# A change to a kernel

A Trainium2 kernel in Tile for eight cores. Each change is traced through the code before it is run; then its result is given, and at the end why.

## The inputs

From the reference program:

~~~python
kernel_name = 'mk_flamingo_gated_d1_seqx_r4_7ec5dc'
~~~

The reference program's inputs, by name, type and shape, before any split over the cores:

~~~text
x: bfloat16 [32, 112, 256]
ctx_512: bfloat16 [32, 375, 128]
g_xattn: bfloat16 [1]
g_ffn: bfloat16 [1]
L0_xattn_Wq: bfloat16 [256, 256]
L0_xattn_bq: bfloat16 [256]
L0_xattn_Wk: bfloat16 [128, 256]
L0_xattn_bk: bfloat16 [256]
L0_xattn_Wv: bfloat16 [128, 256]
L0_xattn_bv: bfloat16 [256]
L0_xattn_Wo: bfloat16 [256, 256]
L0_xattn_bo: bfloat16 [256]
L0_ffn_Wg: bfloat16 [256, 8]
L0_ffn_W1: bfloat16 [8, 256, 1024]
L0_ffn_b1: bfloat16 [8, 1024]
L0_ffn_W2: bfloat16 [8, 1024, 256]
L0_ffn_b2: bfloat16 [8, 256]
~~~

## The kernel

This version passes the check below.

~~~python
import numpy as np
import ml_dtypes
import concourse.bass as bass
from concourse import mybir
dt = mybir.dt
AF = mybir.ActivationFunctionType
ALU = mybir.AluOpType
AX = mybir.AxisListType
BF, F32 = dt.bfloat16, dt.float32
ALL = ("core_a", "core_b", "hbm")
NB, LQ, LK, DM, DI, NH, DK = 4, 112, 375, 256, 128, 16, 16
KC = 125
NTOK, CAP, FF = 3584, 896, 1024
ROUNDS = 5
BIG = 8192.0
def input_shard_spec():
    return {
        "x": (ALL, None, None),
        "ctx_512": (ALL, None, None),
        "L0_ffn_W1": (ALL, None, None),
        "L0_ffn_b1": (ALL, None),
        "L0_ffn_W2": (ALL, None, None),
        "L0_ffn_b2": (ALL, None),
    }
def _tables():
    p = np.arange(128)
    bf = np.zeros((128, 704), np.float32)
    bf[:, 0:128] = np.eye(128)
    bf[:, 128:256] = np.arange(128)[None, :]
    bf[:, 256:384] = 1.0
    lt = (p[:, None] % 16 == 0) & (p[:, None] // 16 < p[None, :] // 16)
    bf[:, 384:512] = lt
    rowid = np.zeros((128, 32), np.int64)
    for b in range(4):
        for r in range(8):
            rowid[:, b * 8 + r] = r * 448 + np.minimum(p, 111) * 4 + b
    bf[:, 512:544] = rowid // 64
    bf[:, 544:576] = rowid % 64
    bf[:, 576:592] = (p[:, None] % 16) == np.arange(16)[None, :]
    bf[:, 592:599] = np.arange(7)[None, :]
    f = np.zeros((128, 160), np.float32)
    f[:, 0:128] = np.eye(128)
    f[:, 128] = (p // 16) % 2 == 0
    f[:, 129] = (p // 16) % 2 == 1
    f[:, 130] = 224.0 * (p // 16) + BIG - 1.0
    for k in range(ROUNDS):
        f[:, 132 + k] = 2.0 / 17.0 ** (k + 1)
        f[:, 140 + k] = (p % 16 + 1) * 2.0 / 17.0 ** (k + 1)
    for m in range(4):
        bf[:, 608 + m] = (p // 16) % 4 == m
    return bf.astype(ml_dtypes.bfloat16), f
def kernel(tc, ins, outs):
    nc = tc.nc
    v, a, g, t, sp = nc.vector, nc.scalar, nc.gpsimd, nc.tensor, nc.sync
    tb_np, tf_np = _tables()
    tb_d = nc.inline_tensor(tb_np, name="tabb")
    tf_d = nc.inline_tensor(tf_np, name="tabf")
    Hall = nc.dram_tensor("h_all", [NTOK, DM], BF)
    Dd = nc.dram_tensor("d_own", [NTOK, DM], BF)
    Hv = Hall[:, :].rearrange("(r p b) f -> r p b f", r=8, p=LQ)
    Dv = Dd[:, :].rearrange("(s p b) f -> s p b f", s=8, p=LQ)
    RG = [list(range(8))]
    with tc.sbuf_pool(name="sb", bufs=1) as sb, tc.psum_pool(name="ps", bufs=1) as ps:
        def S(shape, dtype, name, bufs=1):
            return sb.tile(shape, dtype, name=name, tag=name, bufs=bufs)
        def W(shape, dtype, name):
            return ps.tile(shape, dtype, name=name, tag="w", bufs=3)
        def W2(shape, dtype, name):
            return ps.tile(shape, dtype, name=name, tag="po", bufs=1)
        x_sb = S([LQ, NB, DM], BF, "x_sb")
        ctx = S([KC, 12, DI], BF, "ctx")
        wk = S([128, DM], BF, "wk")
        wv = S([128, DM], BF, "wv")
        wq = S([128, 2, DM], BF, "wq")
        wo = S([128, 2, DM], BF, "wo")
        tb = S([128, 704], BF, "tb")
        tf = S([128, 160], F32, "tf")
        wg = S([128, 2, 8], BF, "wg")
        bqc = S([128, 2], BF, "bqc")
        bvc = S([128, 2], BF, "bvc")
        bor = S([1, DM], BF, "bor")
        gg = S([128, 2], BF, "gg")
        w1 = S([128, 2, FF], BF, "w1")
        w2 = S([128, 8, DM], BF, "w2")
        b1c = S([128, 8], BF, "b1c")
        b2r = S([1, DM], BF, "b2r")
        zt = S([128, 1792], BF, "zt")
        vpad = S([KC, 12, NH, 32], BF, "vpad")
        eps = S([LQ, 1], F32, "eps")
        half = S([LQ, 1], F32, "half")
        ctx_v = ins["ctx_512"][:, :, :].rearrange("b (c p) d -> p (b c) d", p=KC)
        x_v = ins["x"][:, :, :].rearrange("b p d -> p b d")
        sp.dma_start(x_sb[:, 0:1, :], x_v[:, 0:1, :])
        a.dma_start(ctx[:, 0:3, :], ctx_v[:, 0:3, :])
        sp.dma_start(tb[:, 0:128], tb_d[:, 0:128])
        a.dma_start(tb[:, 608:612], tb_d[:, 608:612])
        a.dma_start(wk[:], ins["L0_xattn_Wk"][:, :])
        a.dma_start(ctx[:, 3:12, :], ctx_v[:, 3:12, :])
        sp.dma_start(wq[:], ins["L0_xattn_Wq"][:, :].rearrange("(c p) n -> p c n", p=128))
        g.dma_start(bqc[:], ins["L0_xattn_bq"][:].rearrange("(c p) -> p c", p=128))
        sp.dma_start(tf[:], tf_d[:, :])
        sp.dma_start(x_sb[:, 1:4, :], x_v[:, 1:4, :])
        sp.dma_start(wv[:], ins["L0_xattn_Wv"][:, :])
        sp.dma_start(bvc[:], ins["L0_xattn_bv"][:].rearrange("(c p) -> p c", p=128))
        sp.dma_start(wo[:], ins["L0_xattn_Wo"][:, :].rearrange("(c p) n -> p c n", p=128))
        sp.dma_start(bor[:], ins["L0_xattn_bo"][:].rearrange("(o n) -> o n", o=1))
        sp.dma_start(gg[:, 0:1], ins["g_xattn"][:].rearrange("(o n) -> o n", o=1).broadcast_to([128, 1]))
        sp.dma_start(gg[:, 1:2], ins["g_ffn"][:].rearrange("(o n) -> o n", o=1).broadcast_to([128, 1]))
        sp.dma_start(tb[:, 128:608], tb_d[:, 128:608])
        sp.dma_start(wg[:], ins["L0_ffn_Wg"][:, :].rearrange("(c p) n -> p c n", p=128))
        ident, iota128 = tb[:, 0:128], tb[:, 128:256]
        onesm, ltri = tb[:, 256:384], tb[:, 384:512]
        thi, tlo = tb[:, 512:544], tb[:, 544:576]
        maskj, iota7 = tb[:, 576:592], tb[:, 592:599]
        identf = tf[:, 0:128]
        fin = S([LQ, NB, 8, DM], BF, "fin")
        L = S([128, NB, LQ], F32, "L")
        Lr = S([128, NB * LQ], F32, "Lr")
        Rcv = S([LQ, NB, 8, DM], BF, "Rcv")
        wu = S([128, 512], BF, "wu")
        v.memset(wu[:], 0.5)
        cm = tc.collective(replica_groups=RG, shared_outs=[Hall[:, :], Lr[:], Rcv[:], fin[:]], sems=13)
        with cm as cc:
            s_h, s_l, s_d, s_f = cc.sems[0:4], cc.sems[4], cc.sems[5:9], cc.sems[9:13]
            xn = S([LQ, NB, DM], BF, "xn")
            xnT = S([128, 2, NB, LQ], BF, "xnT")
            qp = S([128, 2, 4, NB, LQ], BF, "qp")
            q0 = S([128, 2, NB, LQ], BF, "q0")
            bq2 = S([128, 2], F32, "bq2")
            bqm = S([128, 4], F32, "bqm")
            msk = S([128, 4], F32, "msk")
            ctxT = S([128, 12, KC], BF, "ctxT")
            kT = S([128, 2, 12, KC], BF, "kT")
            x1 = S([LQ, NB, DM], F32, "x1")
            hrow = S([LQ, NB, DM], BF, "hrow")
            hT = S([128, 2, NB, LQ], BF, "hT")
            bo2 = S([1, DM], BF, "bo2")
            bo3 = S([LQ, DM], F32, "bo3")
            xb = S([LQ, NB, DM], F32, "xb")
            ones1 = onesm[0:1, 0:128]
            wgr = S([128, 2, 8, 16], BF, "wgr")
            tg = S([128, 2], F32, "tg")
            b12 = S([128, 8], F32, "b12")
            wgc = S([128, 2, 1], BF, "wgc")
            wgs = S([128, 1], BF, "wgs")
            rr = S([128, 1], F32, "rr")
            lo = S([128, 1], F32, "lo")
            stp = S([128, ROUNDS], F32, "stp")
            jst = S([128, ROUNDS], F32, "jst")
            def stats_v(src):
                st = S([LQ, 6], F32, "lnst", 4)
                mv = S([LQ, 2], F32, "lnmv", 4)
                v.bn_stats(st[:], src)
                v.bn_aggr(mv[:], st[:])
                return mv
            def stats_a(mv):
                rs = S([LQ, 1], F32, "lnrs", 4)
                a.activation(rs[:], mv[:, 1:2], AF.Ln, bias=eps[:])
                a.activation(rs[:], rs[:], AF.Exp, scale=-0.5)
                return mv, rs
            def stats_g(mv):
                rs = S([LQ, 1], F32, "lnrs", 4)
                g.tensor_scalar(rs[:], mv[:, 1:2], 1e-5, None, ALU.add)
                g.tensor_tensor(rs[:], rs[:], half[:], ALU.pow)
                return mv, rs
            def lnapply(eng, src, dst, mr):
                eng.tensor_scalar(dst, src, mr[0][:, 0:1], mr[1][:], ALU.subtract, ALU.mult)
            def x_tr(b):
                pt = W([128, 2, LQ], BF, "ptx")
                for c in range(2):
                    t.transpose(pt[:, c, :], xn[:, b, 128 * c : 128 * c + 128], ident[:LQ, :LQ])
                v.tensor_copy(xnT[:, :, b, :], pt[:])
            def q_mm(b0, b1, hh, eng):
                n = (b1 - b0) * LQ
                pq = W([128, n], F32, "pq")
                for c in range(2):
                    t.matmul(pq[:], wq[:, c, 128 * hh : 128 * hh + 128], xnT[:, c, b0:b1].rearrange("p b i -> p (b i)"), start=c == 0, stop=c == 1)
                dst = q0[:, hh, b0:b1].rearrange("p b i -> p (b i)")
                if eng is a:
                    a.activation(dst, pq[:], AF.Identity, bias=bq2[:, hh : hh + 1])
                else:
                    v.tensor_scalar(dst, pq[:], bq2[:, hh : hh + 1], None, ALU.add)
            def q_mask(b0, b1, hh, eng=g):
                n = b1 - b0
                eng.tensor_tensor(
                    qp[:, hh, :, b0:b1].rearrange("p m b i -> p m (b i)"),
                    q0[:, hh, b0:b1].rearrange("p b i -> p (b i)").unsqueeze(1).broadcast_to([128, 4, n * LQ]),
                    tb[:, 608:612].unsqueeze(2).broadcast_to([128, 4, n * LQ]),
                    ALU.mult,
                )
            def warm(k, n=256, late=False):
                wt = W([128, 512], F32, "wt") if late else ps.tile([128, 512], F32, name="wt", tag="st", bufs=2)
                for _ in range(k):
                    t.matmul(wt[:, 0:n], wu[:, 0:128], wu[:, 0:n], start=True, stop=True)
            def ctx_tr(b, eng):
                pt = W([128, 3, 128], BF, "ptc")
                for c in range(3):
                    t.transpose(pt[:, c, :KC], ctx[:, 3 * b + c, :], ident[:KC, :KC])
                if eng is a:
                    a.activation(ctxT[:, 3 * b : 3 * b + 3, :], pt[:, :, :KC], AF.Copy)
                else:
                    v.tensor_copy(ctxT[:, 3 * b : 3 * b + 3, :], pt[:, :, :KC])
            def k_proj(b, hh, eng):
                pk = W([128, 3 * KC], F32, "pk")
                t.matmul(pk[:], wk[:, 128 * hh : 128 * hh + 128], ctxT[:, 3 * b : 3 * b + 3, :].rearrange("p c k -> p (c k)"), start=True, stop=True)
                dst = kT[:, hh, 3 * b : 3 * b + 3, :].rearrange("p c k -> p (c k)")
                if eng is a:
                    a.activation(dst, pk[:], AF.Copy)
                else:
                    v.tensor_copy(dst, pk[:])
            def v_proj(b, c):
                pv = W([KC, DM], F32, "pv")
                t.matmul(pv[:], ctxT[:, 3 * b + c, :], wv[:], start=True, stop=True)
                v.tensor_copy(vpad[:, 3 * b + c, :, 0:DK], pv[:].rearrange("p (h d) -> p h d", h=NH))
            sts, pTs, pos_ = {}, {}, {}
            def scores(s):
                b, c, hh = s // 6, s % 6 // 2, s % 2
                st = ps.tile([KC, 2, 512], F32, name="st", tag="st", bufs=2)
                sts[s] = st
                for j in range(2):
                    r0 = 64 * j
                    t.matmul(
                        st[:, j, 0:448].rearrange("p (a i) -> p a i", a=4),
                        kT[r0 : r0 + 64, hh, 3 * b + c, :],
                        qp[r0 : r0 + 64, hh, :, b, :],
                        start=True,
                        stop=True,
                        tile_position=(r0, 0),
                    )
            def expo(s):
                pT = S([KC, 2, 448], BF, "pT", 4)
                pTs[s] = pT
                a.activation(pT[:], sts[s][:, :, 0:448], AF.Exp, scale=0.25)
            def pv_mm(s):
                b, c, hh = s // 6, s % 6 // 2, s % 2
                if s % 6 == 0:
                    pos_[b] = W2([128, 4, LQ], F32, "po")
                po = pos_[b]
                for jj in range(2):
                    G = 2 * hh + jj
                    for j in range(4):
                        t.matmul(
                            po[32 * j : 32 * j + 32, G, :],
                            vpad[:, 3 * b + c, 4 * G + j, :],
                            pTs[s][:, jj, 112 * j : 112 * j + 112],
                            start=s % 6 == 0 and jj == 0,
                            stop=s % 6 == 5 and jj == 1,
                            tile_position=(0, 32 * j),
                        )
            fs = {}
            def f_oT(b):
                oT = S([128, 4, LQ], BF, "oT", 2)
                v.tensor_copy(oT[:], pos_[b][:])
                fs[b, "oT"] = oT
            def f_at(b):
                oT = fs[b, "oT"]
                pn = W([LQ, 4, 4, 32], BF, "pn")
                for G in range(4):
                    t.transpose(pn[:, G].rearrange("p j d -> p (j d)"), oT[:, G, :], ident)
                rc = S([LQ, 16], F32, "rc", 2)
                pn2 = pn[:].rearrange("p g j d -> p (g j) d")
                v.reciprocal(rc[:], pn2[:, :, DK])
                at = S([LQ, NH, DK], BF, "at", 2)
                v.tensor_tensor(at[:], pn2[:, :, 0:DK], rc[:].unsqueeze(2).broadcast_to([LQ, NH, DK]), ALU.mult)
                fs[b, "at"] = at
            def f_aT(b):
                at = fs[b, "at"]
                pa = W([128, 2, LQ], BF, "pa")
                for c in range(2):
                    t.transpose(pa[:, c, :], at[:].rearrange("p h d -> p (h d)")[:, 128 * c : 128 * c + 128], ident[:LQ, :LQ])
                aT = S([128, 2, LQ], BF, "aT", 2)
                v.tensor_copy(aT[:], pa[:])
                fs[b, "aT"] = aT
            def f_x1(b):
                aT = fs[b, "aT"]
                py = W([LQ, DM], F32, "py")
                for c in range(2):
                    t.matmul(py[:], aT[:, c, :], wo[:, c, :], start=c == 0, stop=c == 1)
                v.scalar_tensor_tensor(x1[:, b, :], py[:], tg[:LQ, 0:1], xb[:, b, :], ALU.mult, ALU.add)
            def f_st(b):
                fs[b, "mv"] = stats_v(x1[:, b, :])
            def f_ln(b):
                mr = (stats_a if b >= NB - 2 else stats_g)(fs[b, "mv"])
                lnapply(v, x1[:, b, :], hrow[:, b, :], mr)
                i_h.append(cc.remote_dma_broadcast_einops(Hv[:, :, b], hrow[:, b], remote_sem=s_h[b], repeat="R p f -> S R p f", exact_deps=True))
            i_h = []
            def f_hT(b):
                ph = W([128, 2, LQ], BF, "ph")
                for c in range(2):
                    t.transpose(ph[:, c, :], hrow[:, b, 128 * c : 128 * c + 128], ident[:LQ, :LQ])
                v.tensor_copy(hT[:, :, b, :], ph[:])
            def f_L(b):
                pl = W([128, LQ], F32, "pl")
                for c in range(2):
                    t.matmul(pl[:], wgr[:, c].rearrange("p e j -> p (e j)"), hT[:, c, b, :], start=c == 0, stop=c == 1)
                v.tensor_copy(L[:, b, :], pl[:])
            def tg1():
                v.tensor_scalar(tg[:], gg[:], 2.0, 60.0, ALU.mult, ALU.min)
            def tg2():
                a.activation(tg[:], tg[:], AF.Exp)
                v.tensor_scalar(tg[:], tg[:], 1.0, None, ALU.add)
                v.reciprocal(tg[:], tg[:])
                g.tensor_scalar(tg[:], tg[:], -2.0, 1.0, ALU.mult, ALU.add)
            def bo2f():
                pb = W([1, DM], F32, "pb")
                for c in range(2):
                    t.matmul(pb[:], bvc[:, c : c + 1], wo[:, c, :], start=c == 0, stop=c == 1)
                v.tensor_tensor(bo2[:], pb[:], bor[:], ALU.add)
            def bo3f():
                pb = W([LQ, DM], F32, "pb3")
                t.matmul(pb[:], ones1[:, :LQ], bo2[:], start=True, stop=True)
                v.tensor_scalar(bo3[:], pb[:], tg[:LQ, 0:1], None, ALU.mult)
            def xbf():
                for b in range(NB):
                    g.tensor_tensor(xb[:, b], x_sb[:, b, :], bo3[:], ALU.add)
            def misc2a():
                pid = g.partition_id()
                g.tensor_copy(wgc[:], wg[:, :, bass.ds(pid, 1)])
                wg2 = S([128, 2], F32, "wg2")
                g.tensor_tensor(wg2[:], wgc[:].rearrange("p c o -> p (c o)"), wgc[:].rearrange("p c o -> p (c o)"), ALU.mult)
                g.tensor_tensor(wgs[:], wg2[:, 0:1], wg2[:, 1:2], ALU.add)
            def misc2b():
                pw = W([128, 1], F32, "pw")
                t.matmul(pw[:], onesm, wgs[:], start=True, stop=True)
                v.tensor_scalar(rr[:], pw[:], 1e-20, 16.3 * 16.3, ALU.add, ALU.mult)
                a.activation(rr[:], rr[:], AF.Ln)
                a.activation(rr[:], rr[:], AF.Exp, scale=0.5)
                g.tensor_scalar(lo[:], rr[:], -1.0, None, ALU.mult)
                g.tensor_scalar(stp[:], tf[:, 132 : 132 + ROUNDS], rr[:], None, ALU.mult)
                g.tensor_scalar(jst[:], tf[:, 140 : 140 + ROUNDS], rr[:], None, ALU.mult)
            ET = mybir.EngineType
            with tc.manual_schedule(engines={ET.PE, ET.Activation, ET.DVE, ET.Pool}):
                g.memset(eps[:], 1e-5)
                g.memset(half[:], -0.5)
                a.preload_act_table_set("natural_log_exp_and_others")
                v.memset(vpad[:, 0:3], 0.0)
                v.memset(vpad[:, 0:3, :, DK : DK + 1], 1.0)
                warm(7, 512)
                v.tensor_copy(bq2[:], bqc[:])
                g.tensor_copy(msk[:], tb[:, 608:612])
                g.tensor_tensor(bqm[:], bqc[:, 1:2].broadcast_to([128, 4]), tb[:, 608:612], ALU.mult)
                mrs = [stats_a(stats_v(x_sb[:, 0, :]))]
                g.memset(vpad[:, 3:12, :, DK:32], 0.0)
                ctx_tr(0, a)
                warm(1)
                lnapply(v, x_sb[:, 0, :], xn[:, 0, :], mrs[0])
                x_tr(0)
                k_proj(0, 0, a)
                warm(2)
                q_mm(0, 1, 0, v)
                pq = W([128, LQ], F32, "pq")
                for c in range(2):
                    t.matmul(pq[:], wq[:, c, 128:256], xnT[:, c, 0, :], start=c == 0, stop=c == 1)
                q_mask(0, 1, 0, v)
                k_proj(0, 1, v)
                warm(3)
                for m in range(4):
                    a.activation(qp[:, 1, m, 0], pq[:], AF.Identity, bias=bqm[:, m : m + 1], scale=msk[:, m : m + 1])
                mrs.append(stats_g(stats_v(x_sb[:, 1, :])))
                g.memset(vpad[:, 3:12, :, DK : DK + 1], 1.0)
                ctx_tr(1, v)
                warm(4)
                scores(0)
                v_proj(0, 0)
                lnapply(v, x_sb[:, 1, :], xn[:, 1, :], mrs[1])
                scores(1)
                F = [[] for _ in range(34)]
                F[0] = [lambda: mrs.append(stats_g(stats_v(x_sb[:, 2, :])))]
                F[1] = [lambda: x_tr(1), lambda: k_proj(1, 0, v), lambda: v_proj(0, 1), lambda: mrs.append(stats_g(stats_v(x_sb[:, 3, :]))), tg1]
                F[3] = [lambda: q_mm(1, 2, 0, v), lambda: q_mm(1, 2, 1, v), lambda: q_mask(1, 2, 1), lambda: q_mask(1, 2, 0, v), lambda: k_proj(1, 1, v), lambda: lnapply(g, x_sb[:, 2, :], xn[:, 2, :], mrs[2]), tg2]
                F[4] = [lambda: lnapply(g, x_sb[:, 3, :], xn[:, 3, :], mrs[3])]
                F[5] = [lambda: v_proj(0, 2), lambda: v_proj(1, 0), bo2f, lambda: ctx_tr(2, v), lambda: x_tr(2)]
                F[7] = [lambda: q_mm(2, 3, 0, v), lambda: q_mm(2, 3, 1, v), lambda: q_mask(2, 3, 0), lambda: q_mask(2, 3, 1), lambda: x_tr(3)]
                F[13] = [lambda: q_mm(3, 4, 0, v), lambda: q_mm(3, 4, 1, v), lambda: q_mask(3, 4, 0), lambda: q_mask(3, 4, 1)]
                F[6] = [bo3f]
                F[9] = [xbf, lambda: g.tensor_copy(wgr[:], wg[:].unsqueeze(3).broadcast_to([128, 2, 8, 16]))]
                F[15] = [misc2a]
                for b in range(1, 5):
                    s0 = 6 * b
                    F[s0] = [lambda b=b: f_oT(b - 1)] + F[s0]
                    qs = F[s0 + 1]
                    F[s0 + 1] = []
                    if b < 4:
                        F[s0 + 1] += [lambda b=b: v_proj(b, 1)]
                    if b < 3:
                        F[s0 + 1] += [lambda b=b: k_proj(b + 1, 0, v)]
                    F[s0 + 1] += [lambda b=b: f_at(b - 1)] + qs
                    F[s0 + 3] += [lambda b=b: f_aT(b - 1)]
                    F[s0 + 5] += [lambda b=b: f_x1(b - 1)]
                    F[s0 + (6 if b == 3 else 5)] += [lambda b=b: f_st(b - 1)]
                    if b > 1:
                        F[s0 + 1] += [lambda b=b: f_ln(b - 2)]
                        F[s0 + 3] += [lambda b=b: f_hT(b - 2)]
                        F[s0 + 5] += [lambda b=b: f_L(b - 2)]
                    if b < 4:
                        F[s0 + 3] += [lambda b=b: v_proj(b, 2)]
                    if b < 3:
                        F[s0 + 3] += [lambda b=b: k_proj(b + 1, 1, v)]
                        F[s0 + 5] += [lambda b=b: v_proj(b + 1, 0)]
                    if b == 1:
                        F[s0 + 5] += [lambda b=b: ctx_tr(b + 2, v)]
                F[29] += [lambda: f_ln(3)]
                F[30] += [lambda: f_hT(3), lambda: f_L(3), misc2b]
                F[16] += [lambda: v.tensor_copy(b12[:], b1c[:])]
                for s in range(34):
                    if s < 24:
                        expo(s)
                    if s >= 1 and s + 1 < 24:
                        scores(s + 1)
                    if s % 2 == 0 and 2 <= s <= 24:
                        pv_mm(s - 2)
                        pv_mm(s - 1)
                    for f in F[s]:
                        f()
                    if s == 7:
                        g.memset(zt[:], 0.0)
                        for i in range(4):
                            sp.dma_start(Dd[896 * i : 896 * (i + 1), :].rearrange("(p r) f -> p (r f)", p=128), zt[:])
                        sp.dma_start(b1c[:], ins["L0_ffn_b1"][0, :].rearrange("(c p) -> p c", p=128))
                        sp.dma_start(w1[:], ins["L0_ffn_W1"][0, :, :].rearrange("(c p) n -> p c n", p=128))
                        sp.dma_start(w2[:], ins["L0_ffn_W2"][0, :, :].rearrange("(c p) n -> p c n", p=128))
                        sp.dma_start(b2r[:], ins["L0_ffn_b2"][:, :])
            for b in range(NB):
                cc.wait_inc(s_h[b], i_h[b], acquire=[Hall[:, :]])
            il = cc.remote_dma_broadcast_einops(Lr[:], L[:].rearrange("p b i -> p (b i)"), remote_sem=s_l, rearrange="R (S p) f -> S (R p) f")
            cc.wait_inc(s_l, il, acquire=[Lr[:]])
            junk = S([128, 448], BF, "junk")
            j16 = S([128, 16], BF, "j16")
            for k in range(ROUNDS):
                thr = S([128, 1], F32, "thr", 2)
                cnt = S([128, 1], F32, "cnt", 2)
                cmj = S([128, 16], BF, "cmj", 2)
                m = S([128, 1], F32, "m", 2)
                v.tensor_tensor(thr[:], lo[:], jst[:, k : k + 1], ALU.add)
                v.tensor_scalar(junk[:], Lr[:], thr[:], -224.0, ALU.is_ge, ALU.add, accum_out=cnt[:])
                v.tensor_scalar(cmj[:], maskj, cnt[:], None, ALU.mult)
                pc = W([128, 16], F32, "pc")
                t.matmul(pc[:], onesm, cmj[:], start=True, stop=True)
                v.tensor_scalar(j16[:], pc[:], -896.0, 0.0, ALU.is_ge, ALU.add, accum_out=m[:])
                lo2 = S([128, 1], F32, "lo2", 2)
                v.scalar_tensor_tensor(lo2[:], m[:], stp[:, k : k + 1], lo[:], ALU.mult, ALU.add)
                lo = lo2
            mask = S([128, 448], F32, "mask")
            cnt = S([128, 1], F32, "cnt", 2)
            v.tensor_scalar(mask[:], Lr[:], lo[:], -224.0, ALU.is_ge, ALU.add, accum_out=cnt[:])
            cb = S([128, 1], BF, "cb")
            v.tensor_copy(cb[:], cnt[:])
            po_ = W([128, 1], F32, "po_")
            t.matmul(po_[:], ltri, cb[:], start=True, stop=True)
            off = S([128, 1], F32, "off")
            v.tensor_tensor(off[:], po_[:], tf[:, 130:131], ALU.add)
            onesf = S([128, 448], BF, "onesf")
            g.memset(onesf[:], 1.0)
            cs = S([128, 448], F32, "cs")
            v.tensor_tensor_scan(cs[:], onesf[:], mask[:], off[:], ALU.mult, ALU.add)
            pos = S([128, NB, LQ], F32, "pos")
            v.scalar_tensor_tensor(pos[:].rearrange("p b i -> p (b i)"), mask[:], -BIG, cs[:], ALU.mult, ALU.add)
            pp = W([LQ, NB, 8, 16], F32, "pp")
            for b in range(NB):
                t.transpose(pp[:, b].rearrange("p r j -> p (r j)"), pos[:, b, :], identf)
            posi = S([LQ, 32], dt.int32, "posi")
            v.tensor_copy(posi[:].rearrange("p (b r) -> p b r", b=NB), pp[:, :, :, 0])
            hii = S([LQ, 32], dt.int32, "hii")
            loi = S([LQ, 32], dt.int32, "loi")
            v.tensor_scalar(hii[:], posi[:], 7, None, ALU.logical_shift_right)
            v.tensor_scalar(loi[:], posi[:], 127, None, ALU.bitwise_and)
            hif = S([LQ, 32], BF, "hif")
            lof = S([LQ, 32], F32, "lof")
            v.tensor_copy(hif[:], hii[:])
            v.tensor_copy(lof[:], loi[:])
            bm = S([LQ, 32, 7], BF, "bm")
            v.tensor_tensor(bm[:], hif[:].unsqueeze(2).broadcast_to([LQ, 32, 7]), iota7[:LQ].unsqueeze(1).broadcast_to([LQ, 32, 7]), ALU.is_equal)
            b14 = S([LQ, 32, 2, 7], BF, "b14")
            v.tensor_tensor(b14[:, :, 0, :], bm[:], thi[:LQ].unsqueeze(2).broadcast_to([LQ, 32, 7]), ALU.mult)
            v.tensor_tensor(b14[:, :, 1, :], bm[:], tlo[:LQ].unsqueeze(2).broadcast_to([LQ, 32, 7]), ALU.mult)
            pi = W2([128, 2, 7], F32, "pi")
            for c in range(32):
                ac = S([LQ, 128], BF, "ac", 8)
                v.tensor_scalar(ac[:], iota128[:LQ], lof[:, c : c + 1], None, ALU.is_equal)
                t.matmul(pi[:].rearrange("p a k -> p (a k)"), ac[:], b14[:, c].rearrange("p a k -> p (a k)"), start=c == 0, stop=c == 31)
            il_ = S([128, 7], F32, "il_")
            v.tensor_copy(il_[:], pi[:, 1, :])
            idx = S([128, 7], dt.uint32, "idx")
            v.scalar_tensor_tensor(idx[:], pi[:, 0, :], 64.0, il_[:], ALU.mult, ALU.add)
            yg = S([128, 7, DM], BF, "yg")
            for k in range(7):
                g.indirect_dma_start(yg[:, k, :], None, Hall[:, :], bass.IndirectOffsetOnAxis(ap=idx[:, k : k + 1], axis=0))
            xT = S([128, 2, CAP], BF, "xT")
            gt = S([128, 7], F32, "gt")
            groups = [(0, 2), (2, 4), (4, 7)]
            scat = []
            for k0, k1 in groups:
                N = 128 * (k1 - k0)
                pg = W2([128, 4], F32, "pg")
                for k in range(k0, k1):
                    pt = W([128, 2, 128], BF, "ptg")
                    for c in range(2):
                        t.transpose(pt[:, c, :], yg[:, k, 128 * c : 128 * c + 128], ident)
                    v.tensor_copy(xT[:, :, 128 * k : 128 * k + 128], pt[:])
                    for c in range(2):
                        t.matmul(pg[:, k - k0 : k - k0 + 1], xT[:, c, 128 * k : 128 * k + 128], wgc[:, c, :], start=c == 0, stop=c == 1)
                hid = S([128, 8, 384], BF, "hid", 2)
                for f2 in range(4):
                    pf = ps.tile([128, 2, 512], F32, name="pf", tag="st", bufs=2)
                    for ff in range(2):
                        f = 2 * f2 + ff
                        for c in range(2):
                            t.matmul(pf[:, ff, 0:N], w1[:, c, 128 * f : 128 * f + 128], xT[:, c, 128 * k0 : 128 * k1], start=c == 0, stop=c == 1)
                        a.activation(hid[:, f, 0:N], pf[:, ff, 0:N], AF.Gelu, bias=b12[:, f : f + 1])
                a.activation(gt[:, k0:k1], pg[:, 0 : k1 - k0], AF.Tanh, scale=0.5)
                v.tensor_scalar(gt[:, k0:k1], gt[:, k0:k1], 0.5, 0.5, ALU.mult, ALU.add)
                v.tensor_scalar(gt[:, k0:k1], gt[:, k0:k1], tg[:, 1:2], None, ALU.mult)
                for k in range(k0, k1):
                    py = W([128, DM], F32, "py2")
                    for f in range(8):
                        t.matmul(py[:], hid[:, f, 128 * (k - k0) : 128 * (k - k0) + 128], w2[:, f, :], start=f == 0, stop=False)
                    t.matmul(py[:], ones1, b2r[:], start=False, stop=True)
                    ys = S([128, DM], BF, "ys", 4)
                    v.tensor_scalar(ys[:], py[:], gt[:, k : k + 1], None, ALU.mult)
                    sc = g.indirect_dma_start(Dd[:, :], bass.IndirectOffsetOnAxis(ap=idx[:, k : k + 1], axis=0), ys[:], None)
                    for o in scat:
                        tc.declare_no_dep(sc.ins, o.ins, reason="scatter rows are disjoint")
                    scat.append(sc)
            for b in range(NB):
                i3 = cc.remote_dma_broadcast_einops(Rcv[:, b], Dv[:, :, b], remote_sem=s_d[b], rearrange="R S p f -> S p R f")
                cc.wait_inc(s_d[b], i3, acquire=[Rcv[:, b]])
            res = S([LQ, NB, DM], BF, "res")
            for b in range(NB):
                pr = W([LQ, DM], F32, "pr")
                for r in range(8):
                    t.matmul(pr[:], ident[:LQ, :LQ], Rcv[:, b, r, :], start=r == 0, stop=r == 7)
                v.tensor_tensor(res[:, b, :], pr[:], x1[:, b, :], ALU.add)
                i5 = cc.remote_dma_broadcast_einops(fin[:, b], res[:, b], remote_sem=s_f[b], repeat="R p f -> S p R f")
                cc.wait_inc(s_f[b], i5, acquire=[fin[:, b]])
                ov = outs[0][:, :, :].rearrange("(r b) p f -> p b r f", r=8)
                sp.dma_start(ov[:, b], fin[:, b])
~~~

## The check

Each version is built for the chip and then run in the instruction-level simulator with its race detector on. The run must end, and the outputs must be finite and agree with the reference within bounds. A version can fail by a data race, a semaphore race, a deadlock, NaN or inf, wrong values, a read of memory that it has not written, or a refusal by the build. The simulator fills memory that was never written with NaN and refuses most reads of bytes that still belong to an earlier tile. Tile gives a tile its slot at its first write; tiles of one tag take their slots in the order in which the code first writes them, while other ready work may be reordered; a deadlock over slots is found when the kernel is built.

## Change 1, to the kernel above

~~~diff
--- before.py
+++ after.py
@@ -278,10 +278,10 @@
                     t.matmul(py[:], aT[:, c, :], wo[:, c, :], start=c == 0, stop=c == 1)
                 v.scalar_tensor_tensor(x1[:, b, :], py[:], tg[:LQ, 0:1], xb[:, b, :], ALU.mult, ALU.add)
             def f_st(b):
-                fs[b, "mv"] = stats_v(x1[:, b, :])
+                mv = stats_v(x1[:, b, :])
+                fs[b, "mr"] = (stats_a if b >= NB - 2 else stats_g)(mv)
             def f_ln(b):
-                mr = (stats_a if b >= NB - 2 else stats_g)(fs[b, "mv"])
-                lnapply(v, x1[:, b, :], hrow[:, b, :], mr)
+                lnapply(v, x1[:, b, :], hrow[:, b, :], fs[b, "mr"])
                 i_h.append(cc.remote_dma_broadcast_einops(Hv[:, :, b], hrow[:, b], remote_sem=s_h[b], repeat="R p f -> S R p f", exact_deps=True))
             i_h = []
             def f_hT(b):
@@ -310,9 +310,8 @@
                 pb = W([LQ, DM], F32, "pb3")
                 t.matmul(pb[:], ones1[:, :LQ], bo2[:], start=True, stop=True)
                 v.tensor_scalar(bo3[:], pb[:], tg[:LQ, 0:1], None, ALU.mult)
-            def xbf():
-                for b in range(NB):
-                    g.tensor_tensor(xb[:, b], x_sb[:, b, :], bo3[:], ALU.add)
+            def xbf(b):
+                g.tensor_tensor(xb[:, b], x_sb[:, b, :], bo3[:], ALU.add)
             def misc2a():
                 pid = g.partition_id()
                 g.tensor_copy(wgc[:], wg[:, :, bass.ds(pid, 1)])
@@ -332,6 +331,8 @@
             with tc.manual_schedule(engines={ET.PE, ET.Activation, ET.DVE, ET.Pool}):
                 g.memset(eps[:], 1e-5)
                 g.memset(half[:], -0.5)
+                g.memset(zt[:], 0.0)
+                g.memset(vpad[:, 3:12, :, DK:32], 0.0)
                 a.preload_act_table_set("natural_log_exp_and_others")
                 v.memset(vpad[:, 0:3], 0.0)
                 v.memset(vpad[:, 0:3, :, DK : DK + 1], 1.0)
@@ -340,7 +341,6 @@
                 g.tensor_copy(msk[:], tb[:, 608:612])
                 g.tensor_tensor(bqm[:], bqc[:, 1:2].broadcast_to([128, 4]), tb[:, 608:612], ALU.mult)
                 mrs = [stats_a(stats_v(x_sb[:, 0, :]))]
-                g.memset(vpad[:, 3:12, :, DK:32], 0.0)
                 ctx_tr(0, a)
                 warm(1)
                 lnapply(v, x_sb[:, 0, :], xn[:, 0, :], mrs[0])
@@ -369,11 +369,15 @@
                 F[1] = [lambda: x_tr(1), lambda: k_proj(1, 0, v), lambda: v_proj(0, 1), lambda: mrs.append(stats_g(stats_v(x_sb[:, 3, :]))), tg1]
                 F[3] = [lambda: q_mm(1, 2, 0, v), lambda: q_mm(1, 2, 1, v), lambda: q_mask(1, 2, 1), lambda: q_mask(1, 2, 0, v), lambda: k_proj(1, 1, v), lambda: lnapply(g, x_sb[:, 2, :], xn[:, 2, :], mrs[2]), tg2]
                 F[4] = [lambda: lnapply(g, x_sb[:, 3, :], xn[:, 3, :], mrs[3])]
-                F[5] = [lambda: v_proj(0, 2), lambda: v_proj(1, 0), bo2f, lambda: ctx_tr(2, v), lambda: x_tr(2)]
+                F[5] = [lambda: v_proj(0, 2), lambda: v_proj(1, 0), bo2f, lambda: ctx_tr(2, v)]
+                F[6] += [lambda: x_tr(2)]
                 F[7] = [lambda: q_mm(2, 3, 0, v), lambda: q_mm(2, 3, 1, v), lambda: q_mask(2, 3, 0), lambda: q_mask(2, 3, 1), lambda: x_tr(3)]
                 F[13] = [lambda: q_mm(3, 4, 0, v), lambda: q_mm(3, 4, 1, v), lambda: q_mask(3, 4, 0), lambda: q_mask(3, 4, 1)]
-                F[6] = [bo3f]
-                F[9] = [xbf, lambda: g.tensor_copy(wgr[:], wg[:].unsqueeze(3).broadcast_to([128, 2, 8, 16]))]
+                F[6] += [bo3f]
+                F[8] = [lambda: xbf(0)]
+                F[10] = [lambda: xbf(1)]
+                F[16] = [lambda: xbf(2), lambda: xbf(3)]
+                F[9] = [lambda: g.tensor_copy(wgr[:], wg[:].unsqueeze(3).broadcast_to([128, 2, 8, 16]))]
                 F[15] = [misc2a]
                 for b in range(1, 5):
                     s0 = 6 * b
@@ -413,7 +417,6 @@
                     for f in F[s]:
                         f()
                     if s == 7:
-                        g.memset(zt[:], 0.0)
                         for i in range(4):
                             sp.dma_start(Dd[896 * i : 896 * (i + 1), :].rearrange("(p r) f -> p (r f)", p=128), zt[:])
                         sp.dma_start(b1c[:], ins["L0_ffn_b1"][0, :].rearrange("(c p) -> p c", p=128))
~~~

### Trace

1. Hunks in diff order.
 - `f_st`/`f_ln`: the `stats_a`/`stats_g` call moves from `f_ln` into `f_st`. It touches tag `lnrs` (4 slots), tag `lnmv` (4 slots) and the key `fs[b, "mr"]`.
 - `xbf` becomes `xbf(b)`, one Pool add per b, touching `xb`, `x_sb` and `bo3`.
 - `g.memset(zt[:], 0.0)` and `g.memset(vpad[:, 3:12, :, DK:32], 0.0)` move to the head of the Pool stream, and their old places are deleted.
 - `x_tr(2)` moves from F[5] to F[6]; it touches tag `w` (3 PSUM slots) and `xnT[:, :, 2, :]`.
 - `xbf` is split over F[8], F[10] and F[16]; F[9] keeps the `wgr` copy.

2. Do any list assignments discard entries? `F[6] += [lambda: x_tr(2)]` finds the empty list made by `F = [[] for _ in range(34)]`. `F[6] += [bo3f]` appends to it. The loop with b=1 then does `F[s0] = [f_oT(0)] + F[s0]`, so F[6] is f_oT(0), x_tr(2), bo3f. F[8] and F[10] are assigned once, and the loop touches only 6, 7, 9 and 11 for b=1. F[16] is assigned xbf(2), xbf(3) and later receives `F[16] += [... b12 ...]`. For b=2 the loop touches 12, 13, 15 and 17. Nothing is lost.

3. Is `fs[b, "mr"]` set before each use? The trips are:
 - b=0: f_st in F[11], f_ln in F[13].
 - b=1: f_st in F[17], f_ln in F[19].
 - b=2: f_st goes to F[s0+6] = F[24], and b=4 then prepends f_oT(3), giving [f_oT(3), f_st(2)]; f_ln(2) is in F[25].
 - b=3: F[29] is f_x1(3), f_st(3), f_L(2), and then `F[29] += [lambda: f_ln(3)]`.

 Each writer is traced before its reader. The key "mv" has no remaining reader, because `f_ln` now uses "mr".

4. Can the earlier `rs` tiles deadlock over `lnrs`? First writes come in this order: x0, x1, x2 (F[0]), x3 (F[1]), f0 (F[11]), f1 (F[17]), f2 (F[24]), f3 (F[29]). That is the same sequence as before the change, eight tiles over four slots. f0 needs the slot of x0, whose last reader is `lnapply(v, x_sb[:, 0, :], ...)` before the loop. f1 needs the slot of x1, read just before `scores(1)`. f2 needs x2's slot, read by the Pool `lnapply` in F[3]; f3 needs x3's, read in F[4]. All those readers are issued many steps earlier. `lnmv` follows the same pattern and its allocation points have not moved: f0's mv takes x0's slot at F[11]. The slot argument closes with no wait pointing to a later instruction.

5. Does the Pool stream now block itself by waiting on DVE? The order of its compute work from step 8 is xbf(0), wgr, xbf(1), stats_g(0) at F[11], the q_masks at F[13], misc2a at F[15], xbf(2), xbf(3) at F[16], stats_g(1) at F[17]. stats_g(0) needs `xb[:, 0, :]` from Pool at F[8], earlier on the same queue, plus PE's `py`. PE at F[11] needs aT(0) from F[9]. No one of these waits for a Pool instruction after stats_g(0). The q_mask(3,4) work behind it is needed first by scores(18), issued at s=17. Every edge runs from earlier-traced code to later-traced code, so a stall can cost time but cannot close a cycle.

6. Does the ACT stream suffer? stats_a(2) is issued in F[24], after expo(23), the last expo. stats_a(3) is in F[29] and misc2b in F[30]. They use `AF.Ln` and `AF.Exp`, which the preloaded `natural_log_exp_and_others` set contains, as the Trainium skill's ScalarE page says. The `eps` bias was written at the head.

7. Is `xb[:, b]` written before f_x1(b) reads it? f_x1(0) is in F[11] with xbf(0) in F[8]; f_x1(1) in F[17] with xbf(1) in F[10]; f_x1(2) in F[23] and f_x1(3) in F[29] with both writers in F[16]. `bo3` is written by bo3f in F[6] on DVE, before the first xbf in F[8]; its `bo2` comes from F[5] and its `tg` from tg2 in F[3]. The Tile dependency tracking covers Pool's read of `bo3`. The operands are SBUF tiles with 112 partitions from partition 0, so Pool may take them. All four slices of `xb` are covered: 0, 1, 2 and 3.

8. Does x_tr(2) in F[6] still precede its consumers? It reads `xn[:, 2, :]`, written by the Pool `lnapply` in F[3]. Its result feeds q_mm(2,3,·) in F[7], which after the loop sits behind v_proj(1,1), k_proj(2,0) and f_at(0). scores(12), the first for b=2, is issued at s=11. Could the moved `ptx` tile hold a `w` slot across a blocked allocation? It is written by PE and drained by `v.tensor_copy` inside the same function, before the `pb3` tile of bo3f is opened. The DVE copy ahead of it, f_oT(0), waits only for pv_mm(5), which PE issued earlier in step 6. So three slots suffice.

9. Do the moved memsets keep their order with other writers?
 - `vpad[:, 3:12, :, DK:32]` is zeroed first, and the later `g.memset(vpad[:, 3:12, :, DK : DK + 1], 1.0)` still follows it on Pool. The ones in column 16 therefore survive, and the reciprocal of the denominator stays valid.
 - Both memsets cover the same 125 partitions. The Trainium skill's GPSIMD page warns about a Pool instruction reading partitions that a different core wrote; here each core rewrites its own partitions, and Tile sees the overlap besides.
 - DVE's `v.memset(vpad[:, 0:3], 0.0)` covers chunks 0 to 2, disjoint from 3:12.
 - v_proj writes only `0:DK`, disjoint from DK:32.
 - The first reader of the padding for chunk 3 is pv_mm(6) at s=8.

10. Does `zt` lose its order with the zero fills of `Dd`? The memset is now traced before the four `sp.dma_start(Dd[...], zt[:])`, so the read-after-write edge remains. `sp` is not in the `manual_schedule` engine set, so these fills may move earlier. That conflicts with nothing: the next accesses to `Dd` are the scatters and the `Dv` reads, traced later with tracked dependencies. No later write to `zt` exists. `zt` has its own tag, so its earlier slot displaces no tile and the space does not grow.

11. Do remote sends change? `i_h.append(...)` stays in `f_ln` after the `hrow` write, for b = 0, 1, 2, 3 in order. `wait_inc(s_h[b], i_h[b], ...)` is unchanged. No semaphore, count or destination changed.

12. Weighing: the edit is a reordering with the same arithmetic. The riskiest new access is stats_g(0) on Pool in F[11], writing an `lnrs` slot ahead of the q_mask work and waiting on DVE. It is closed by `F[s0 + 5] += [lambda b=b: f_x1(b - 1)]`, whose inputs are all issued earlier, and by the x0 reader before the loop. No fault was found, so the forecast is a pass.

Verdict before the run: it passes the check (chance of passing: 95 in 100).

### Result

The version passed the check.

## Why change 1 passed

A near version read memory that it had not written, or went out of bounds:

~~~text
concourse.bass_interp.WorkerFailure: Worker process crashed during simulation: 1 (exit code 1), 2 (exit code 1), 3 (exit code 1), 4 (exit code 1), 5 (exit code 1), 6 (exit code 1), 7 (exit code 1), 8 (exit code 1)
Worker 1 raised RuntimeError: Attempt to read data for sbuf tensor xnT_149 (id: 33) accessed memory that's uninitialized
(The other workers' errors are in this exception's `raised`, and on stderr.)
~~~

From that version to this one:

~~~diff
--- before.py
+++ after.py
@@ -374,5 +374,5 @@
                 F[7] = [lambda: q_mm(2, 3, 0, v), lambda: q_mm(2, 3, 1, v), lambda: q_mask(2, 3, 0), lambda: q_mask(2, 3, 1), lambda: x_tr(3)]
                 F[13] = [lambda: q_mm(3, 4, 0, v), lambda: q_mm(3, 4, 1, v), lambda: q_mask(3, 4, 0), lambda: q_mask(3, 4, 1)]
-                F[6] = [bo3f]
+                F[6] += [bo3f]
                 F[8] = [lambda: xbf(0)]
                 F[10] = [lambda: xbf(1)]
~~~

The weak point is the construction of F[6]. The change drops `lambda: x_tr(2)` from F[5] and adds `F[6] += [lambda: x_tr(2)]`. The line for `bo3f` comes later in the printed order, and as `F[6] += [bo3f]` it appends, so F[6] becomes f_oT(0), x_tr(2), bo3f once the b=1 trip has prepended its entry. x_tr(2) is the only writer of `xnT[:, :, 2, :]`; q_mm(2, 3, 0, v) and q_mm(2, 3, 1, v) in F[7] read that slice.

The near version differs only in `F[6] = [bo3f]`. That assignment replaces the list, so x_tr(2) is never called. `xn[:, 2, :]` is still written, but nothing transposes it. q_mm then reads a slice no instruction wrote. All eight workers crash; the one error printed, worker 1's, reports a read of uninitialized memory in `xnT_149`. The message names the tensor, not the slice or reader; the code gives them. Slice 2 is the only one left unwritten, since x_tr(0), x_tr(1) and x_tr(3) are each still called before the matmuls that read their slices, and q_mm(2, 3, 0, v) is the first reader of slice 2.

The deciding rule comes from the code: a Python assignment whose right side leaves out the old list discards its earlier entries, and `+=` keeps them.

On a chip. No chip run of this version is shown, and a pass in the simulator leaves that open.

The trace in hindsight. Step 2 decided it: it followed `F[6] += [lambda: x_tr(2)]` and the later append of `bo3f` and found that nothing is lost, which is the point the near version breaks. Step 8 then placed x_tr(2) ahead of q_mm in F[7].



Step 12 ranked stats_g(0) on Pool as the riskiest access, while the near run shows that the F[6] list was the fragile place. The passing run settles the doubts of steps 4, 5 and 8 about slot or queue cycles for this build. Step 10 rested on how the builder treats `sp` outside `manual_schedule`, which the printed lines do not fully show.

To carry over. When a change moves work between per-step lists, execute every later assignment to the same list entry by hand, and confirm that each buffer slice's only writer is still called before its reader. One `=` where `+=` is needed can, as in the near version, drop that writer without any error until the read.
